# A change to a kernel

A Trainium2 kernel in raw Bass. Each change is traced through the code before it is run; then its result is given, and at the end why.

## The inputs

From the reference program:

~~~python
kernel_name = 'mk_adaln_d1_jaxref_r4_11f3d8'
~~~

The reference program's inputs, by name, type and shape:

~~~text
L0_attn_hidden_states: float32 [4, 1024, 512]
L0_attn_q_w: float32 [512, 512]
L0_attn_q_b: float32 [512]
L0_attn_k_w: float32 [32, 512]
L0_attn_k_b: float32 [32]
L0_attn_v_w: float32 [32, 512]
L0_attn_v_b: float32 [32]
L0_attn_o_w: float32 [512, 512]
L0_attn_o_b: float32 [512]
L0_ffn_SU_ug: float32 [512]
L0_ffn_SU_dp: float32 [2048]
L0_ffn_Wscale_ug: float32 [4096]
L0_ffn_Wscale_dp: float32 [512]
L0_ffn_W_up: float32 [2048, 512]
L0_ffn_W_gate: float32 [2048, 512]
L0_ffn_W_down: float32 [512, 2048]
L0_c: float32 [4, 512]
L0_wmod: float32 [512, 3072]
~~~

## The kernel

This version passes the check below. Parts that the changes do not touch are left out, as marked.

~~~python
import concourse.bass as bass
from concourse import mybir
from contextlib import ExitStack
F32 = mybir.dt.float32
F32R = mybir.dt.float32r
ALU = mybir.AluOpType
ACT = mybir.ActivationFunctionType
AX = mybir.AxisListType
P = 128
D = 512
KT = D // P
HEADS = 16
HD = D // HEADS
GROUPS = KT
FF = 2048
FT = FF // P
HALF = 512
SCALE = HD ** -0.5
# ... lines 19 to 38 stand in the diff
NORM_PIECES = {1: (0,), 2: (1, 3), 3: (4, 2), 4: (5,)}
LAST_MAX_STEP = HEADS - 3
SIDE_STEP, SIDE_AT = {}, 0
for _n in FIRST_STEPS + LOOP_STEPS:
    SIDE_STEP[_n] = SIDE_AT
# ... lines 44 to 64 left out
class Chain:
    def __init__(self, engine, sem):
        self.engine, self.sem, self.base, self.n = engine, sem, 0, 0
    def link(self, instruction):
        self.n += 1
        instruction.then_inc(self.sem, 1)
        self.engine.wait_ge(self.sem, self.base + self.n)
# ... lines 72 to 78 left out
def program(nc, io, B, S):
    TT = S // P
# ... lines 81 to 83 left out
    inverse_dram = nc.dram_tensor("inverse_sums_dram", (4, S), F32).ap()
    qw_dram = nc.dram_tensor("qw_split_dram", (GROUPS + 1, P, 2, KT, P), F32).ap()
    ctx = ExitStack()
    with ctx:
        def sem(name):
            return ctx.enter_context(nc.semaphore(name))
        def sb(stack, name, shape, dt=F32):
            return stack.enter_context(nc.sbuf_tensor(name, shape, dt))
        bank = [ctx.enter_context(nc.psum_tensor(f"bank{n}", [P, 2, HALF], F32)) for n in range(4)]
        ident = sb(ctx, "ident", [P, P])
        mod = sb(ctx, "mod", [P, 4, KT, B])
        eps = sb(ctx, "eps", [P, 1])
        with ExitStack() as attention:
            T = dict(
                ow=sb(attention, "ow_split", [P, 2, KT, D], F32R),
                kvw=sb(attention, "kvw_split", [P, 2, KT, P], F32R),
                identr=sb(attention, "identr", [P, P], F32R),
                mask_kq=sb(attention, "mask_kq", [P, P], F32R),
                mask_qk=sb(attention, "mask_qk", [P, P], F32R),
                kvb=sb(attention, "kvb", [P, 1]),
                ga=sb(attention, "ga", [P, B, D]), ob=sb(attention, "ob_split", [2, D], F32R), ones=sb(attention, "ones2", [2, P], F32R),
                x=sb(attention, "x", [P, TT, D]), x_in=[sem(f"x_in{t}") for t in range(TT)],
                st6=sb(attention, "ln_stats", [P, TT, 6]), mv=sb(attention, "ln_mean_var", [P, TT, 2]),
# ... lines 107 to 113 stand in the diff
            attention_phase(nc, io, B, S, sem, lambda *a: sb(attention, *a), bank, ident, mod, eps, T, qw_dram, inverse_dram, x1_dram)
        with ExitStack() as ffn:
            W = dict(
                ug=sb(ffn, "w_upgate", [P, KT, 2, FF]), d=sb(ffn, "w_down", [P, FT, D]),
                sug=sb(ffn, "scale_upgate", [P, 2, FT]), gbw=sb(ffn, "gbw", [P, B, D]),
                x1=sb(ffn, "x1_in", [P, 2, HALF // P, D]), x1_in=[sem("x1_in0"), sem("x1_in1")],
            )
            with ExitStack() as temps:
                ffn_setup(nc, io, B, sem, lambda *a: sb(temps, *a), bank, W, gains_dram, x1_dram)
            ffn_phase(nc, io, B, S, sem, lambda *a: sb(ffn, *a), bank, ident, mod, eps, W, x1_dram)
def layer_norm_statistics(nc, dve, chain, T, eps, b, t):
    dve.wait_ge(T["x_in"][t], 16 * (b + 1))
    tiles = len(T["x_in"])
    last = nc.vector.bn_stats(T["st6"][:, t, :], T["x"][:, t, :])
    if t == tiles - 1:
        chain.link(last)
        nc.vector.memset(eps[:], EPS)
        for n in range(tiles):
            last = nc.vector.bn_aggr(T["mv"][:, n, :], T["st6"][:, n, :])
        last.then_inc(T["stats_ready"], 1)
def layer_norm_tile(nc, dve, chain, T, b, t):
    x, mv, rs = T["x"], T["mv"], T["rs"]
    if t == 0:
        dve.wait_ge(T["sd_ready"], b + 1)
        chain.link(nc.vector.reciprocal(rs[:, 1, :], rs[:, 0, :]))
    nc.vector.tensor_scalar(x[:, t, :], x[:, t, :], mv[:, t, 0:1], rs[:, 1, t:t + 1],
                            ALU.subtract, ALU.mult).then_inc(T["xn_ready"], 1)
def layer_norm_deviations(nc, act, T, eps, b):
    act.wait_ge(T["stats_ready"], b + 1)
    nc.scalar.activation(T["rs"][:, 0, :], T["mv"][:, :, 1], ACT.Sqrt, bias=eps[:]).then_inc(T["sd_ready"], 1)
def attention_setup(nc, io, B, sem, sb, bank, ident, mod, eps, T, qw_dram, gains_dram):
# ... lines 145 to 149 left out
    oraw = sb("ow_raw", [P, KT, D])
# ... lines 151 to 159 left out
    with nc.Block() as block:
        @block.sync
        def _(sp):
# ... lines 163 to 171 left out
            sp.dma_start(oraw[:], io["owT"].rearrange("(k p) n -> p k n", p=P)).then_inc(w_in, 16)
            for r in range(3):
                sp.dma_start(kvraw[:, :, r * HD:(r + 1) * HD], io["kwT"].rearrange("(k p) n -> p k n", p=P)).then_inc(w_in, 16)
                sp.dma_start(T["kvb"][r * HD:(r + 1) * HD, :], io["kb"]).then_inc(bias_in, 16)
# ... lines 176 to 181 left out
            sp.dma_start(T["ga"][:], gains_dram[0:1].to_broadcast([P, B, D])).then_inc(ga_in, 16)
            sp.wait_ge(split_ready, 1)
            for g in range(GROUPS + 1):
                at = g % GROUPS * P
                sp.dma_start(qw_dram[g], qsp[:, :, :, at:at + P].bitcast(F32)).then_inc(qw_out, 16)
            sp.wait_ge(qw_out, 16 * (GROUPS + 1))
            sp.wait_ge(ob_split, 1)
            for part in range(2):
                sp.dma_start(T["ob"][part:part + 1, :].bitcast(F32), obs[:, part, :].bitcast(F32)).then_inc(qw_out, 16)
            sp.wait_ge(qw_out, 16 * (GROUPS + 3))
            sp.wait_ge(ga_in, 16)
        @block.gpsimd
        def _(pool):
# ... lines 195 to 204 left out
        def _(act):
# ... lines 206 to 209 left out
        def _(pe):
# ... lines 211 to 216 left out
            for n, m in enumerate((0, 1, 3, 4)):
                pe.wait_ge(wm_in[m], 16)
                for o in range(KT):
                    for k in range(KT):
                        last = nc.tensor.matmul(bank[0][:, 0, (n * KT + o) * B:(n * KT + o + 1) * B],
                                                wm[:, m, k, o * P:(o + 1) * P], cs[:, k, :],
                                                start=(k == 0), stop=(k == KT - 1))
            last.then_inc(mod_done, 1)
        @block.vector
# ... lines 226 to 232 stand in the diff
            floored(nc, chain, gains[:].rearrange("b g n -> b (g n)"), bank[1][0:B].rearrange("b g n -> b (g n)"), fl, g_ready)
            for t in range(len(T["x_in"])):
                layer_norm_statistics(nc, dve, chain, T, eps, 0, t)
            for t in range(len(T["x_in"])):
                layer_norm_tile(nc, dve, chain, T, 0, t)
            dve.wait_ge(w_in, 96)
            chain.link(nc.vector.tensor_copy(qsp[:, 0], qraw[:]))
            nc.vector.tensor_tensor(qsp[:, 1], qraw[:], qsp[:, 0].bitcast(F32), ALU.subtract).then_inc(split_ready, 1)
# ... lines 241 to 245 left out
            nc.vector.tensor_copy(T["identr"][:], ident[:])
            nc.vector.tensor_copy(T["mask_kq"][:], mk[:, 0, :])
# ... lines 248 to 254 left out
            nc.vector.tensor_tensor(obs[:, 1, :], obr[:], obs[:, 0, :].bitcast(F32), ALU.subtract).then_inc(ob_split, 1)
def floored(nc, chain, out, g, tmp, ready):
    chain.link(nc.vector.tensor_copy(tmp[:, 0, :], g))
    chain.link(nc.vector.tensor_scalar(tmp[:, 2, :], tmp[:, 0, :], 0.0, 2.0, ALU.is_ge, ALU.mult))
    nc.vector.tensor_scalar(tmp[:, 2, :], tmp[:, 2, :], 1.0, None, ALU.subtract)
    chain.link(nc.vector.scalar_tensor_tensor(out=tmp[:, 1, :], in0=tmp[:, 0, :], scalar=-1.0, in1=tmp[:, 0, :],
                                              op0=ALU.mult, op1=ALU.max))
    nc.vector.scalar_tensor_tensor(out=out, in0=tmp[:, 1, :], scalar=0.25, in1=tmp[:, 2, :],
                                   op0=ALU.max, op1=ALU.mult).then_inc(ready, 1)
# ... lines 264 to 279 stand in the diff
    qst = sb("q_stacks", [98, 4, S], F32R)
    kv = sb("kv", [P, S])
# ... lines 282 to 290 stand in the diff
    x1_ready, xr_in = sem("x1_ready"), [sem("xr_in0"), sem("xr_in1")]
    x1_out = [sem(f"x1_out{n}") for n in range(2)]
    modb_ready, xt_done, h_ready = sem("modb_ready"), sem("xt_done"), sem("h_ready")
    ht_lo = [sem("ht_lo0"), sem("ht_lo1")]
    kst_ready, vt_done, vs_ready = sem("kst_ready"), sem("vt_done"), sem("vs_ready")
    qw_in, q_hi = sem("qw_in"), sem("q_hi")
    q_loaded = [sem(f"q_loaded{n}") for n in range(4)]
    m_loaded = [sem(f"m_loaded{n}") for n in range(4)]
# ... lines 299 to 310 stand in the diff
        return SIDE_STEP[n] + 2 * (n in Q_STEPS) + i
    def side_taken(engine, b, n, g=0):
        r, use = side_use(b, n, g)
        engine.wait_ge(side_free[r], use + 1)
    class Edge:
        def __init__(self, b, has_next):
            self.prev, self.next = b, (0 if b is None else b + 1) if has_next else None
            self.side_b = 0 if b is None else b
# ... lines 319 to 322 left out
    def all_steps(engine, step, b, chain=None, per_pass=0):
        for n in FIRST_STEPS:
            step(b, n, 0)
        with engine.Fori(0, PASSES) as g:
            if chain:
                inner = chain.loop(g, per_pass)
            for n in LOOP_STEPS:
                step(b, n, g)
            if chain:
                chain.end(inner, PASSES)
        for n in LAST_STEPS:
            step(b, n, 0)
    def batches(engine, batch, edge, chain=None, per_batch=0):
        edge(Edge(None, True))
        with engine.Fori(0, B - 1) as b:
            if chain:
                outer = chain.loop(b, per_batch)
            batch(b, True)
            edge(Edge(b, True))
            if chain:
                chain.end(outer, B - 1)
        batch(B - 1, False)
        edge(Edge(B - 1, False))
    with nc.Block() as block:
        @block.sync
        def _(sp):
            def fetch_group(group):
                sp.dma_start(qw[:].bitcast(F32), qw_dram[group]).then_inc(qw_in, 16)
                sp.dma_start(qb[:], io["qb"][group]).then_inc(qw_in, 16)
            def load_stack(b, n, g):
                s = n % 4
                sp.wait_ge(scored, (b * HEADS + 4 * g + n - 3) * NU if n >= 3 else b * HEADS * NU)
                for part, of in enumerate((0, 0, 1)):
                    sp.dma_start(qst[part * HD:(part + 1) * HD, s, :].bitcast(F32), qs[s * HD:(s + 1) * HD, of, :].bitcast(F32)).then_inc(q_loaded[s], 16)
            def load_max(b, n, side_b, side_n, g):
                s = n % 4
                side_taken(sp, side_b, side_n, g)
                sp.dma_start(qst[96:98, s, :].bitcast(F32).rearrange("r (t q) -> r t q", q=P), mr[:, s, :].bitcast(F32)).then_inc(m_loaded[s], 16)
            def gather(b, n, g):
# ... lines 362 to 378 stand in the diff
            def step(b, n, g):
                if n in Q_STEPS:
                    side_taken(sp, b, SIDE_STEP[n] + 1, g)
                    fetch_group(g + (n + 3) // 4 + 1)
                if n == 0 or (n % 4 and n + 3 < HEADS):
                    load_stack(b, n + 3, g)
                if n <= LAST_MAX_STEP:
                    load_max(b, n + 2, b, side_of_max(n, NS - 1), g)
                if n % 4 == 3 and n + 4 < HEADS:
                    load_stack(b, n + 4, g)
                gather(b, n, g)
                if n % 4 == 3:
                    spread_inverses(b, g + n // 4)
            def batch(b, has_next):
# ... lines 393 to 399 left out
            def edge(e):
# ... lines 401 to 405 left out
                for t in range(TT):
                    if e.prev is not None:
                        sp.wait_ge(x1_ready, (e.prev + 1) * TT + t + 1)
                        sp.dma_start(x1_dram[e.prev, t], x1[:, t % 2, :]).then_inc(x1_out[t % 2], 16)
# ... lines 410 to 416 left out
            for n in range(2):
                sp.wait_ge(x1_out[n], 16 * B * TT // 2)
            sp.wait_ge(qw_in, 32 * (B * GROUPS + 1))
        @block.scalar
        def _(act):
            def side_copy(b, n, g, out, bias, rows=P, width=HALF):
                r, use = side_use(b, n, g)
                act.wait_ge(side_full[r], use + 1)
                if bias is None:
                    ins = nc.scalar.activation(out, side[0:rows, r, 0:width], ACT.Copy)
                else:
                    ins = nc.scalar.activation(out, side[0:rows, r, 0:width], ACT.Identity, bias=bias)
                ins.then_inc(side_free[r], 1)
            def queries(b, group, h, side_b, side_n, g):
                r, use = side_use(side_b, side_n, g)
                if h == 0:
                    act.wait_ge(q_loaded[3], 48 * (b * GROUPS + group))
                act.wait_ge(side_full[r], use + 1)
                nc.scalar.activation(qs[:, 0, h * HALF:(h + 1) * HALF], side[:, r, :], ACT.Identity, bias=qb[:]).then_inc(q_hi, 1)
            def max_rows(n, side_b, side_n, g):
                side_copy(side_b, side_n, g, mr[:, n % 4, :], None, rows=16, width=P)
            def modulation(b):
# ... lines 439 to 466 stand in the diff
                        layer_norm_deviations(nc, act, T, eps, b + 1)
                if n == 15:
                    evacuate(b, n, g, 1)
                if n <= LAST_MAX_STEP:
                    max_rows(n + 2, b, side_of_max(n, NS - 1), g)
            def batch(b, has_next):
                all_steps(act, lambda b, n, g: step(b, n, g, has_next), b)
            def edge(e):
                if e.next is None:
                    return
                if e.prev is None:
                    modulation(0)
                act.wait_ge(modb_ready, e.next + 1)
                for h in range(2):
                    for k in range(KT):
# ... lines 482 to 489 stand in the diff
                    queries(e.next, 0, h, e.side_b, e.side("q", h), 0)
                max_rows(0, e.side_b, e.side("max", 0, NS - 1), 0)
                act.wait_ge(vt_done, e.next + 1)
                nc.scalar.activation(vs[:, :, 0:HD], obank[:, 0, 0:TT * HD].rearrange("p (t d) -> p t d", t=TT), ACT.Copy).then_inc(vs_ready, 1)
                max_rows(1, e.side_b, e.side("max", 1, NS - 1), 0)
# ... lines 495 to 524 stand in the diff
            chain = Chain(dve, dve_step)
            nc.vector.memset(tmp[:, 0, :], 0.0).then_inc(x1_ready, TT)
            def reduce_slot(side_b, side_n, g, i):
                r, use = side_use(side_b, side_n, g)
                dve.wait_ge(side_full[r], use + 1)
                for qt, k0, w, col in SLOTS[i]:
                    out = m1[:, qt:qt + 1] if k0 == 0 else m2[:, qt - 4:qt - 3]
                    last = nc.vector.tensor_reduce(out, side[:, r, col:col + w], AX.X, ALU.max)
                last.then_inc(side_free[r], 1)
            def merge_maxima(last_slots, last_transposed, side_b, g):
# ... lines 535 to 540 left out
                chain.link(nc.vector.tensor_scalar(nm[:, 0:8], m1[:], -1.0, None, ALU.mult))
                nc.vector.scalar_tensor_tensor(out=nm[:, 8:16], in0=m1[:], scalar=-1.0, in1=nm[:, 0:8].bitcast(F32),
                                               op0=ALU.mult, op1=ALU.subtract).then_inc(nm_ready, 1)
            def split_queries(b, group, h, side_b, side_n, g):
                r, use = side_use(side_b, side_n, g)
                dve.wait_ge(q_hi, 2 * (b * GROUPS + group) + h + 1)
                at = slice(h * HALF, (h + 1) * HALF)
# ... lines 548 to 554 stand in the diff
                at = slice(half * HALF, (half + 1) * HALF)
# ... lines 556 to 599 stand in the diff
                        dve.wait_ge(h_ready, e.next * 2 * KT + k + 1)
                        nc.vector.tensor_tensor(ht[:, 1, k, 0:HALF], hs[:, k, :], ht[:, 0, k, 0:HALF].bitcast(F32),
                                                ALU.subtract).then_inc(ht_lo[0], 1)
                if e.prev is not None:
                    invert_sums(e.prev, 3)
                if e.next is not None:
                    split_queries(e.next, 0, 0, e.side_b, e.side("q", 0), 0)
                if e.prev is not None:
                    for piece in range(6):
                        normalise(piece, e.prev, GROUPS - 1, GROUPS - 1)
                if e.next is not None:
                    split_queries(e.next, 0, 1, e.side_b, e.side("q", 1), 0)
                    side_taken(dve, e.side_b, e.side("kv", 1))
                    chain.link(nc.vector.tensor_copy(kst[0:96, :], kv[0:96, :]))
                    nc.vector.tensor_tensor(kst[32:64, :], kv[32:64, :], kst[32:64, :].bitcast(F32), ALU.subtract).then_inc(kst_ready, 1)
                for key in e.order:
                    if key[0] == "out":
                        project_tile(e, key[1])
                    elif key[0] == "max" and key[2] < NS - 1:
                        n, i = key[1:]
                        reduce_slot(e.side_b, e.side(*key), 0, i)
# ... lines 621 to 630 stand in the diff
                nc.vector.tensor_tensor(tmp[:, 0, :], side[:, r, :], T["ga"][:, e.prev, :], ALU.mult).then_inc(side_free[r], 1)
                dve.wait_ge(side_free[r], use + 1)
                dve.wait_ge(x1_out[t % 2], 16 * (e.prev * TT // 2 + t // 2))
# ... lines 634 to 640 stand in the diff
                r, use = side_use(b, n, g)
                pe.wait_ge(side_free[r], use)
                return r
            def product(out, weights, moving, kts, last=True):
                for k in range(kts):
                    for a, m in ((0, 0), (0, 1), (1, 0)):
                        ins = nc.tensor.matmul(out, weights(a, k), moving(m, k), start=(k == 0 and a + m == 0),
                                               stop=(last and k == kts - 1 and a == 1))
                return ins
            def project_q(b, group, h, side_b, side_n, g):
                pe.wait_ge(qw_in, 32 * (b * GROUPS + group + 1))
                r = side_bank(side_b, side_n, g)
                product(side[:, r, :], lambda p, k: qw[:, p, k, :],
                        lambda p, k: ht[:, p, k, h * HALF:(h + 1) * HALF], KT).then_inc(side_full[r], 1)
            def max_slot(b, n, g, i, side_b, side_n):
                s = n % 4
                r = side_bank(side_b, side_n, g)
                if i == NS - 1:
                    pe.wait_ge(nm_ready, b * HEADS + 4 * g + n + 1)
                    nc.tensor.transpose(side[0:16, r, 0:P], nm[:].bitcast(F32), ident[:]).then_inc(side_full[r], 1)
                    return
                if i == 0:
                    pe.wait_ge(q_loaded[s], 48 * (b * GROUPS + g + n // 4 + 1))
                for qt, k0, w, col in SLOTS[i]:
                    diagonal = k0 + w == (qt + 1) * P
                    last = nc.tensor.matmul(side[:, r, col:col + w], qst[0:96, s, qt * P:(qt + 1) * P], kst[0:96, k0:k0 + w],
                                            start=True, stop=not diagonal)
                    if diagonal:
                        last = nc.tensor.matmul(side[:, r, col + w - P:col + w], identr[:], T["mask_qk"][:],
                                                start=False, stop=True)
                last.then_inc(side_full[r], 1)
            def score(b, n, g, u):
                s = n % 4
# ... lines 674 to 724 stand in the diff
                    for h in range(2):
                        pe.wait_ge(xn_ready, e.next * TT + (h + 1) * TT // 2)
                        for k in range(KT):
# ... lines 728 to 734 stand in the diff
                    if key[0] == "kv":
                        h = key[1]
                        pe.wait_ge(ht_lo[h], (e.next + 1) * KT)
                        r = side_bank(e.side_b, e.side(*key))
                        product(side[:, r, :], lambda p, k: kvw[:, p, k, :],
                                lambda p, k: ht[:, p, k, h * HALF:(h + 1) * HALF], KT).then_inc(side_full[r], 1)
                    elif key[0] == "q":
                        project_q(e.next, 0, key[1], e.side_b, e.side(*key), 0)
                    elif key[0] == "out":
                        t = key[1]
                        if t == 0:
                            pe.wait_ge(group_normed, (e.prev + 1) * GROUPS)
# ... lines 747 to 750 left out
                    else:
                        n, i = key[1:]
                        if (n, i) == (0, 0):
                            pe.wait_ge(kst_ready, e.next + 1)
                        if (n, i) == (0, NS - 1):
                            side_taken(pe, e.side_b, e.side("kv", 1))
                            pe.wait_ge(o_free[0], e.next * HEADS)
# ... lines 758 to 766 left out
def ffn_setup(nc, io, B, sem, sb, bank, W, gains_dram, x1_dram):
# ... lines 768 to 775 left out
        sem(n) for n in ("su_ready", "crossed", "crossed_pool", "folded", "evacuated"))
# ... lines 777 to 783 left out
    def tiles(fold):
# ... lines 785 to 787 left out
        at = slice(c * P, (c + 1) * P)
        return [(down[:, f:f + 4, at], [(down[:, f + i, at], slice(i * P, (i + 1) * P), KT + f + i) for i in range(4)])
                for f in range(0, FT, 4)]
    def butterflies(engine, chain, fold, scratch, done, count):
# ... lines 792 to 796 left out
        for stage in range(stages):
# ... lines 798 to 800 left out
            last = engine.tensor_tensor(o[:, :, 1], i[:, :, 0], i[:, :, 1], ALU.subtract)
# ... lines 802 to 804 left out
        chain.engine.wait_ge(done, count)
    with nc.Block() as block:
        @block.sync
        def _(sp):
            def load_chunk(c):
                src = io["w_up"] if c < CH // 2 else io["w_gate"]
                at = c * HALF % FF
                sp.dma_start(chunk(c), src.rearrange("(k p) n -> p k n", p=P)[:, :, at:at + HALF]).then_inc(ug_in[c], 16)
# ... lines 813 to 822 left out
            sp.dma_start(wsd[:], io["ws_dp"].to_broadcast([P, D])).then_inc(gb_in, 16)
            sp.dma_start(W["gbw"][:], gains_dram[1:2].to_broadcast([P, B, D])).then_inc(gb_in, 16)
            sp.wait_ge(gb_in, 48)
        @block.gpsimd
        def _(pool):
# ... lines 828 to 834 left out
        def _(act):
# ... lines 836 to 845 left out
        def _(pe):
            pe.wait_ge(small_in, 48)
            n = 0
            for fold in folds:
                by, done = (by_pool, crossed_pool) if fold in by_pool else (by_dve, crossed)
                pe.wait_ge(done, by.index(fold) + 1)
                for operand, _ in tiles(fold):
                    if n >= 4:
                        pe.wait_ge(evacuated, n - 3)
                    nc.tensor.matmul(bank[n % 4 // 2][:, n % 2, :], had[:], operand, start=True, stop=True).then_inc(folded, 1)
                    n += 1
        @block.vector
        def _(dve):
            chain = Chain(dve, dve_step)
            for n, fold in enumerate(by_dve):
# ... lines 861 to 865 left out
                if n == 0:
                    dve.wait_ge(small_in, 48)
                    nc.vector.tensor_scalar(su[:, 0:KT], su[:, 0:KT], float(D) ** -0.5, None, ALU.mult)
                    nc.vector.tensor_scalar(su[:, KT:], su[:, KT:], float(FF) ** -0.5, None, ALU.mult).then_inc(su_ready, 1)
            dve.wait_ge(gb_in, 48)
            nc.vector.tensor_tensor(W["gbw"][:], W["gbw"][:], wsd[:].unsqueeze(1).to_broadcast([P, B, D]), ALU.mult)
def ffn_phase(nc, io, B, S, sem, sb, bank, ident, mod, eps, W, x1_dram):
    NT = HALF // P
    up, gate, acc = bank[0], bank[1], (bank[2], bank[3])
    modb = sb("mod_batch2", [P, 2, KT, 1])
    x1, x1_in = W["x1"], W["x1_in"]
    xn = sb("x1_normed", [P, NT, D])
    hs = sb("h2_t", [P, KT, HALF])
    ht = sb("h2_t_split", [P, 2, KT, HALF], F32R)
# ... lines 880 to 887 left out
        sem(n) for n in ("stats2_ready", "sd2_ready", "xn2_ready", "xt2_done", "h2_ready", "ht2_ready"))
# ... lines 889 to 894 left out
    def pairs(engine, body, chain=None, per_pass=0):
# ... lines 896 to 903 left out
    def h_bank(k):
        return bank[k % 2][:, k // 2, :]
    def blocks(engine, block_of, chain=None, per_batch=0):
# ... lines 907 to 915 left out
    with nc.Block() as block:
        @block.gpsimd
        def _(pool):
# ... lines 919 to 923 left out
        def _(sp):
# ... lines 925 to 931 left out
        def _(act):
            def deviations(b, blk):
                nc.scalar.activation(modb[:], mod[:, 2:4, :, at_tile(b)], ACT.Copy)
                act.wait_ge(stats_ready, blk + 1)
                nc.scalar.activation(rs[:, 0, :], mv[:, :, 1], ACT.Sqrt, bias=eps[:]).then_inc(sd_ready, 1)
            def modulate(blk, ks):
                for k in ks:
                    act.wait_ge(xt_done, blk * KT + k + 1)
                    nc.scalar.activation(hs[:, k, :], h_bank(k), ACT.Identity,
                                         bias=modb[:, 0, k, :], scale=modb[:, 1, k, :]).then_inc(h_ready, 1)
            def cast_ug(f, s, at):
                act.wait_ge(ug_done, f - 1)
                nc.scalar.activation(wr[s][0][:], W["ug"][:, :, :, bass.ds(at * P, P)], ACT.Copy).then_inc(ug_cast, 1)
            nc.scalar.activation(wr[0][0][:], W["ug"][:, :, :, 0:P], ACT.Copy).then_inc(ug_cast, 1)
            nc.scalar.activation(dr[0][0][:], W["d"][:, 0, :], ACT.Copy).then_inc(d_cast, 1)
            deviations(0, 0)
            modulate(0, range(KT))
            def block_of(b, h, has_next):
                blk = 2 * b + h
                def body(p, first, last):
                    for e in range(2):
                        f, s = blk * FT + 2 * p + e, e
                        ends = last and e == 1
                        at = 0 if ends else 2 * p + e + 1
# ... lines 956 to 958 left out
                        nc.scalar.activation(sg[:, s, :], gate[:, s, :], ACT.Silu,
                                             scale=W["sug"][:, 1, bass.ds(2 * p + e, 1)]).then_inc(silu_done, 1)
                        if has_next and ends:
                            modulate(blk + 1, (0, 1))
                        if has_next or not ends:
                            act.wait_ge(d_done, f)
                            nc.scalar.activation(dr[1 - s][0][:], W["d"][:, at_tile(at), :], ACT.Copy).then_inc(d_cast, 1)
# ... lines 966 to 972 left out
        def _(dve):
            chain = Chain(dve, dve_step)
            nc.vector.memset(tmp[:, 0, :], 0.0).then_inc(out_ready, 2 * NT)
            def statistics(batch, half, blk):
                dve.wait_ge(x1_in[half], 16 * (batch + 1))
# ... lines 978 to 991 left out
            def split_h(blk, ks):
                for k in ks:
                    dve.wait_ge(h_ready, blk * KT + k + 1)
                    chain.link(nc.vector.tensor_copy(ht[:, 0, k, :], hs[:, k, :]))
                    nc.vector.tensor_tensor(ht[:, 1, k, :], hs[:, k, :], ht[:, 0, k, :].bitcast(F32),
                                            ALU.subtract).then_inc(ht_ready, 1)
            def split_ug(f, s, at):
                dve.wait_ge(ug_cast, f + 1)
                nc.vector.tensor_tensor(wr[s][1][:], W["ug"][:, :, :, bass.ds(at * P, P)], wr[s][0][:].bitcast(F32),
                                        ALU.subtract).then_inc(ug_ready, 1)
            def split_d(f, s, at):
                dve.wait_ge(d_cast, f + 1)
                nc.vector.tensor_tensor(dr[s][1][:], W["d"][:, at_tile(at), :], dr[s][0][:].bitcast(F32), ALU.subtract).then_inc(d_ready, 1)
# ... lines 1005 to 1009 left out
            def block_of(b, h, has_next):
                blk = 2 * b + h
                def body(p, first, last):
                    for e in range(2):
                        f, s = blk * FT + 2 * p + e, e
                        ends = last and e == 1
                        at = 0 if ends else 2 * p + e + 1
# ... lines 1017 to 1021 left out
                        ins = nc.vector.scalar_tensor_tensor(out=y[:], in0=up[:, s, :], scalar=W["sug"][:, 0, bass.ds(2 * p + e, 1)],
                                                             in1=sg[:, s, :], op0=ALU.mult, op1=ALU.mult)
                        ins.then_inc(y_mul, 1)
# ... lines 1025 to 1041 left out
                for t in range(NT):
                    chain.link(nc.vector.tensor_tensor(tmp[:, t % 2, :], acc[t // 2][:, t % 2, :], W["gbw"][:, b, :], ALU.mult))
                    dve.wait_ge(stored[t % 2], 16 * (blk * NT // 2 + t // 2))
                    ins = nc.vector.tensor_tensor(out_sb[:, t % 2, :], tmp[:, t % 2, :], x1[:, h, t, :], ALU.add)
# ... lines 1046 to 1048 left out
        def _(pe):
# ... lines 1050 to 1100 left out
def kernel(**inputs):
# ... lines 1102 to 1106 left out
    B, S, _ = x.shape
# ... lines 1108 to 1129 left out
~~~

## The check

Each version is built for the chip and then run in the instruction-level simulator with its race detector on. The run must end, and the outputs must be finite and agree with the reference within bounds. A version can fail by a data race, a semaphore race, a deadlock, NaN or inf, wrong values, a read of memory that it has not written, or a refusal by the build. The simulator fills memory that was never written with NaN and refuses most reads of bytes that still belong to an earlier tile.

## Change 1, to the kernel above

~~~diff
--- before.py
+++ after.py
@@ -19,20 +19,25 @@
 EPS = 1e-5
 BIG = 2.0 ** 100
 UNITS = [
-    (0, [(0, 0, 512, 0)]), (0, [(1, 128, 384, 0), (3, 384, 128, 384)]), (0, [(2, 256, 256, 0)]),
-    (1, [(0, 512, 512, 0)]), (1, [(1, 512, 512, 0)]), (1, [(2, 512, 512, 0)]), (1, [(3, 512, 512, 0)]),
-    (1, [(4, 512, 512, 0)]), (1, [(5, 640, 384, 0), (7, 896, 128, 384)]), (1, [(6, 768, 256, 0)]),
+    (0, 1024, [(0, 0, 512, 0, 0), (1, 128, 384, 1, 0), (3, 384, 128, 1, 384)],
+     [(0, 0, 0, 256, 0), (1, 1, 128, 192, 512), (0, 0, 256, 256, 256), (1, 1, 320, 192, 704), (1, 3, 384, 128, 896)]),
+    (0, 256, [(2, 256, 256, 0, 0)], [(0, 2, 256, 128, 0), (1, 2, 384, 128, 128)]),
+    (1, 1024, [(0, 512, 512, 0, 0), (1, 512, 512, 1, 0)],
+     [(0, 0, 512, 256, 0), (1, 1, 512, 256, 512), (0, 0, 768, 256, 256), (1, 1, 768, 256, 768)]),
+    (1, 1024, [(2, 512, 512, 0, 0), (3, 512, 512, 1, 0)],
+     [(0, 2, 512, 256, 0), (1, 3, 512, 256, 512), (0, 2, 768, 256, 256), (1, 3, 768, 256, 768)]),
+    (1, 1024, [(4, 512, 512, 0, 0), (5, 640, 384, 1, 0), (7, 896, 128, 1, 384)],
+     [(0, 4, 512, 256, 0), (1, 5, 640, 192, 512), (0, 4, 768, 256, 256), (1, 5, 832, 192, 704), (1, 7, 896, 128, 896)]),
+    (1, 256, [(6, 768, 256, 0, 0)], [(0, 6, 768, 128, 0), (1, 6, 896, 128, 128)]),
 ]
 NU = len(UNITS)
-C0_UNITS = sum(c == 0 for c, _ in UNITS)
+C_UNITS = [[u for u in range(NU) if UNITS[u][0] == c] for c in range(2)]
 RING = 4
-LAG = 3
-ON_POOL = [u % 5 in (0, 2, 4) for u in range(NU)]
 SLOTS = [
     [(3, 0, 512, 0)], [(4, 0, 512, 0)], [(5, 0, 512, 0)], [(6, 0, 512, 0)], [(7, 0, 512, 0)], [(7, 512, 512, 0)],
     [(6, 512, 384, 0), (0, 0, 128, 384)], [(2, 0, 384, 0), (4, 512, 128, 384)], [(5, 512, 256, 0), (1, 0, 256, 256)],
 ]
-SLOT_UNITS = [0, 0, 1, 2, 3, 4, 5, 6, 6]
+SLOT_UNITS = [0, 0, 1, 1, 2, 2, 3, 3, 4]
 NS = len(SLOTS) + 1
 FIRST_STEPS, LOOP_STEPS, LAST_STEPS, PASSES = (0, 1), (2, 3, 4, 5), (10, 11, 12, 13, 14, 15), 2
 Q_STEPS, NORM_STEPS = (1, 5), (5, 13)
@@ -107,7 +112,7 @@
                 rs=sb(attention, "ln_rstd", [P, 2, TT]),
                 stats_ready=sem("stats_ready"), sd_ready=sem("sd_ready"), xn_ready=sem("xn_ready"),
                 kst=sb(attention, "k_stack", [98, S], F32R),
-                vs=sb(attention, "v_split_ones", [P, TT, 3 * HD], F32R),
+                vs=sb(attention, "v_ones", [P, TT, 2 * HD]),
             )
             with ExitStack() as temps:
                 attention_setup(nc, io, B, sem, lambda *a: sb(temps, *a), bank, ident, mod, eps, T, qw_dram, gains_dram)
@@ -226,7 +231,7 @@
         def _(dve):
             chain = Chain(dve, dve_step)
             nc.vector.memset(T["kst"][96:98, :].bitcast(F32), 1.0)
-            nc.vector.memset(T["vs"][:, :, 2 * HD:3 * HD].bitcast(F32), 1.0)
+            nc.vector.memset(T["vs"][:, :, HD:2 * HD], 1.0)
             chain.link(nc.vector.memset(ones[:], 1.0))
             nc.vector.tensor_copy(T["ones"][:], ones[:])
             dve.wait_ge(g_done, 1)
@@ -264,16 +269,15 @@
 def attention_phase(nc, io, B, S, sem, sb, bank, ident, mod, eps, T, qw_dram, inverse_dram, x1_dram):
     TT = S // P
     side, obank = bank[2], bank[3]
-    def scores(n):
-        return bank[n // 2][:, n % 2, :]
+    def h_bank(k):
+        return bank[k // 2][:, k % 2, :]
     ow, kvw, identr, kst, vs = T["ow"], T["kvw"], T["identr"], T["kst"], T["vs"]
     x, x_in, xn_ready = T["x"], T["x_in"], T["xn_ready"]
     modb = sb("mod_batch", [P, 2, KT, 1])
     xr = sb("x_residual", [P, 2, D])
     ht = sb("h_t_split", [P, 2, KT, S], F32R)
-    pr = sb("probs", [P, RING, HALF])
-    prs = [sb(f"probs_split{n}", [P, 2, HALF], F32R) for n in range(RING)]
-    hs = pr[:]
+    pr = sb("probs", [P, RING, 2 * HALF])
+    hs = pr[:, :, 0:HALF]
     qw = sb("qw_group", [P, 2, KT, P], F32R)
     qb = sb("qb_group", [P, 1])
     qs = sb("q_split", [P, 2, S], F32R)
@@ -282,9 +286,9 @@
     m1, m2 = sb("max_first", [P, 8]), sb("max_second", [P, 4])
     nm = sb("neg_max", [P, 2 * 8], F32R)
     mr = sb("neg_max_rows", [16, 4, P], F32R)
-    oraw = sb("o_raw", [2 * HD + 1, S])
+    oraw = sb("o_raw", [2 * HD, 2, S])
     sums = sb("sums", [P, S // HD])
-    og = sb("o_group", [P, 3, S])
+    og = sb("o_group", [P, 2, S])
     ot = sb("o_split", [P, 2, KT, S], F32R)
     x1 = sb("x1_out", [P, 2, D])
     tmp = sb("x1_tmp", [P, 1, D])
@@ -299,12 +303,11 @@
     side_full, side_free = [sem("side_full0"), sem("side_full1")], [sem("side_free0"), sem("side_free1")]
     nm_ready, scored, exped = sem("nm_ready"), sem("scored"), sem("exped")
     sums_inverted, inverse_out, inverse_in = sem("sums_inverted"), sem("inverse_out"), sem("inverse_in")
-    lo_dve, lo_pool, o_summed, vs_lo = sem("lo_dve"), sem("lo_pool"), sem("o_summed"), sem("vs_lo")
-    pv_done, o_free = sem("pv_done"), [sem("o_free0"), sem("o_free1")]
-    gathered, group_normed = sem("gathered"), sem("group_normed")
+    pv_done, o_copied, o_free = sem("pv_done"), [sem("o_copied0"), sem("o_copied1")], [sem("o_free0"), sem("o_free1")]
+    gathered, group_normed = [sem("gathered0"), sem("gathered1")], sem("group_normed")
     dve_step = sem("attn_dve_step")
-    def lo_count(head, u, on_pool):
-        return head * ON_POOL.count(on_pool) + ON_POOL[:u + 1].count(on_pool)
+    def scores(s):
+        return bank[s % 2][:].rearrange("p a n -> p (a n)")
     def side_use(b, n, g=0):
         return n % 2, (n - SIDE_FIRST) // 2 + b * (SIDE_ALL // 2) + g * (SIDE_PER_PASS // 2)
     def side_of_max(n, i):
@@ -362,17 +365,16 @@
                 j = n % 4
                 for c in range(2):
                     sp.wait_ge(o_free[c], b * HEADS + 4 * g + n + 1)
-                sp.dma_start(sums[j * HD:(j + 1) * HD, :], oraw[2 * HD:2 * HD + 1, :].rearrange("r (t q) -> r t q", q=S // HD)).then_inc(gathered, 16)
+                sp.dma_start(sums[j * HD:(j + 1) * HD, :], oraw[HD:HD + 1, n % 2, :].rearrange("r (t q) -> r t q", q=S // HD)).then_inc(gathered[n % 2], 16)
                 if j == 0 and n:
                     sp.wait_ge(group_normed, b * GROUPS + g + n // 4)
-                for part in range(2):
-                    sp.dma_start(og[j * HD:(j + 1) * HD, part, :], oraw[part * HD:(part + 1) * HD, :]).then_inc(gathered, 16)
+                sp.dma_start(og[j * HD:(j + 1) * HD, 0, :], oraw[0:HD, n % 2, :]).then_inc(gathered[n % 2], 16)
             def spread_inverses(b, group):
                 sp.wait_ge(sums_inverted, b * GROUPS + group + 1)
                 sp.dma_start(inverse_dram.rearrange("j (t q) -> (j t) q", q=S // HD), sums[:]).then_inc(inverse_out, 16)
                 sp.wait_ge(inverse_out, 16 * (b * GROUPS + group + 1))
                 for j in range(4):
-                    sp.dma_start(og[j * HD:(j + 1) * HD, 2, :], inverse_dram[j:j + 1, :].to_broadcast([HD, S])).then_inc(inverse_in, 16)
+                    sp.dma_start(og[j * HD:(j + 1) * HD, 1, :], inverse_dram[j:j + 1, :].to_broadcast([HD, S])).then_inc(inverse_in, 16)
             def load_residual(b, t):
                 sp.wait_ge(x1_ready, b * TT + TT + t - 1 if t > 1 else (b + 1) * TT)
                 sp.dma_start(xr[:, t % 2, :], io["x"][b, t]).then_inc(xr_in[t % 2], 16)
@@ -439,28 +441,24 @@
                 nc.scalar.activation(modb[:], mod[:, 0:2, :, bass.ds(b, 1)], ACT.Copy).then_inc(modb_ready, 1)
             def evacuate(b, n, g, c):
                 head = b * HEADS + 4 * g + n
-                act.wait_ge(pv_done, head * NU + (C0_UNITS, NU)[c])
+                act.wait_ge(pv_done, head * NU + C_UNITS[c][-1] + 1)
                 if c == 0:
-                    act.wait_ge(gathered, 48 * head)
-                nc.scalar.activation(oraw[:, c * HALF:(c + 1) * HALF], obank[0:2 * HD + 1, c, :], ACT.Copy).then_inc(o_free[c], 1)
+                    act.wait_ge(gathered[n % 2], 32 * (b * HEADS // 2 + 2 * g + n // 2))
+                nc.scalar.activation(oraw[:, n % 2, c * HALF:(c + 1) * HALF], obank[0:2 * HD, c, :], ACT.Copy).then_inc(o_copied[c], 1)
             def step(b, n, g, has_next):
                 if n in Q_STEPS:
                     for h in range(2):
                         queries(b, g + (n + 3) // 4, h, b, SIDE_STEP[n] + h, g)
-                for u, (c, parts) in enumerate(UNITS):
+                for u, (c, width, _, _) in enumerate(UNITS):
                     unit = (b * HEADS + 4 * g + n) * NU + u
-                    s = (n * NU + u) % RING
-                    width = sum(p[2] for p in parts)
+                    s = n * NU + u
                     act.wait_ge(scored, unit + 1)
                     if n > 0 or u >= RING:
                         act.wait_ge(pv_done, unit - RING + 1)
-                    ins = nc.scalar.activation(pr[:, s, 0:width], scores(s)[:, 0:width], ACT.Exp, scale=SCALE)
-                    if ON_POOL[u]:
-                        ins = nc.scalar.activation(prs[s][:, 0, 0:width], scores(s)[:, 0:width], ACT.Exp, scale=SCALE)
-                    ins.then_inc(exped, 1)
-                    if u == LAG and n > 0:
+                    nc.scalar.activation(pr[:, s % RING, 0:width], scores(s)[:, 0:width], ACT.Exp, scale=SCALE).then_inc(exped, 1)
+                    if u == 0 and n > 0:
                         evacuate(b, n - 1, g, 1)
-                    if u == NU - 2:
+                    if u == C_UNITS[0][-1] + 1:
                         evacuate(b, n, g, 0)
                     if n == 15 and u == 0 and has_next:
                         modulation(b + 1)
@@ -482,8 +480,8 @@
                         act.wait_ge(xt_done, e.next * 2 * KT + h * KT + k + 1)
                         if h:
                             act.wait_ge(ht_lo[0], e.next * KT + k + 1)
-                        nc.scalar.activation(hs[:, k, :], scores(k), ACT.Identity, bias=modb[:, 0, k, :], scale=modb[:, 1, k, :])
-                        nc.scalar.activation(ht[:, 0, k, h * HALF:(h + 1) * HALF], scores(k), ACT.Identity,
+                        nc.scalar.activation(hs[:, k, :], h_bank(k), ACT.Identity, bias=modb[:, 0, k, :], scale=modb[:, 1, k, :])
+                        nc.scalar.activation(ht[:, 0, k, h * HALF:(h + 1) * HALF], h_bank(k), ACT.Identity,
                                              bias=modb[:, 0, k, :], scale=modb[:, 1, k, :]).then_inc(h_ready, 1)
                 for h in range(2):
                     side_copy(e.side_b, e.side("kv", h), 0, kv[:, h * HALF:(h + 1) * HALF], T["kvb"][:])
@@ -495,30 +493,14 @@
             batches(act, batch, edge)
         @block.gpsimd
         def _(pool):
-            def step(b, n, g):
-                for u, (c, parts) in enumerate(UNITS):
-                    if ON_POOL[u]:
-                        head, s, width = b * HEADS + 4 * g + n, (n * NU + u) % RING, sum(p[2] for p in parts)
-                        pool.wait_ge(exped, head * NU + u + 1)
-                        nc.gpsimd.tensor_tensor(prs[s][:, 1, 0:width], pr[:, s, 0:width], prs[s][:, 0, 0:width].bitcast(F32),
-                                                ALU.subtract).then_inc(lo_pool, 1)
-                    if n % 4 == 0 and n and u in (NU - 3, NU - 1):
-                        sum_parts(b, g + n // 4 - 1, (u == NU - 1) * 1)
-            def sum_parts(b, group, half):
-                at = slice(half * HALF, (half + 1) * HALF)
-                pool.wait_ge(gathered, 48 * (b * HEADS + 4 * (group + 1)))
-                nc.gpsimd.tensor_tensor(og[:, 0, at], og[:, 0, at], og[:, 1, at], ALU.add).then_inc(o_summed, 1)
             def batch(b, has_next):
-                all_steps(pool, step, b)
+                pass
             def edge(e):
                 if e.next is not None:
                     for k in range(KT):
                         pool.wait_ge(h_ready, e.next * 2 * KT + KT + k + 1)
                         nc.gpsimd.tensor_tensor(ht[:, 1, k, HALF:S], hs[:, k, :], ht[:, 0, k, HALF:S].bitcast(F32),
                                                 ALU.subtract).then_inc(ht_lo[1], 1)
-                if e.prev is not None:
-                    for half in range(2):
-                        sum_parts(e.prev, GROUPS - 1, half)
             batches(pool, batch, edge)
         @block.vector
         def _(dve):
@@ -548,7 +530,8 @@
                 nc.vector.scalar_tensor_tensor(out=qs[:, 1, at], in0=side[:, r, :], scalar=qb[:], in1=qs[:, 0, at].bitcast(F32),
                                                op0=ALU.add, op1=ALU.subtract).then_inc(side_free[r], 1)
             def invert_sums(b, group):
-                dve.wait_ge(gathered, 48 * (b * HEADS + 4 * (group + 1)))
+                for parity in range(2):
+                    dve.wait_ge(gathered[parity], 64 * (b * GROUPS + group + 1))
                 nc.vector.reciprocal(sums[:], sums[:]).then_inc(sums_inverted, 1)
             def normalise(piece, b, group, to):
                 half, stage = divmod(piece, 3)
@@ -556,44 +539,50 @@
                 if stage == 0:
                     if half == 0:
                         dve.wait_ge(inverse_in, 64 * (b * GROUPS + group + 1))
-                    dve.wait_ge(o_summed, 2 * (b * GROUPS + group) + half + 1)
-                    chain.link(nc.vector.tensor_tensor(og[:, 0, at], og[:, 0, at], og[:, 2, at], ALU.mult))
+                    chain.link(nc.vector.tensor_tensor(og[:, 0, at], og[:, 0, at], og[:, 1, at], ALU.mult))
                 elif stage == 1:
                     chain.link(nc.vector.tensor_copy(ot[:, 0, to, at], og[:, 0, at]))
                 else:
                     last = nc.vector.tensor_tensor(ot[:, 1, to, at], og[:, 0, at], ot[:, 0, to, at].bitcast(F32), ALU.subtract)
                     if half:
                         last.then_inc(group_normed, 1)
+            def add_halves(b, n, g, c):
+                at = slice(c * HALF + (0 if c else P), (c + 1) * HALF)
+                dve.wait_ge(o_copied[c], b * HEADS + 4 * g + n + 1)
+                nc.vector.tensor_tensor(oraw[:, n % 2, at], obank[2 * HD:4 * HD, c, HALF - (at.stop - at.start):HALF],
+                                        oraw[:, n % 2, at], ALU.add).then_inc(o_free[c], 1)
             def step(b, n, g, has_next):
                 if n in Q_STEPS:
                     for h in range(2):
                         split_queries(b, g + (n + 3) // 4, h, b, SIDE_STEP[n] + h, g)
-                for u, (c, parts) in enumerate(UNITS):
+                for u in range(NU):
                     if n <= LAST_MAX_STEP:
                         at = [side_of_max(n, i) for i in range(NS)]
                         for i, at_u in enumerate(SLOT_UNITS):
                             if at_u == u:
                                 reduce_slot(b, at[i], g, i)
-                        if u == SLOT_UNITS[-1] + 1:
+                        if u == SLOT_UNITS[-1]:
                             merge_maxima(at[NS - 3:NS - 1], at[0] - (3 if n in Q_STEPS else 1), b, g)
-                    if not ON_POOL[u]:
-                        head, s, width = b * HEADS + 4 * g + n, (n * NU + u) % RING, sum(p[2] for p in parts)
-                        dve.wait_ge(exped, head * NU + u + 1)
-                        chain.link(nc.vector.tensor_copy(prs[s][:, 0, 0:width], pr[:, s, 0:width]))
-                        nc.vector.tensor_tensor(prs[s][:, 1, 0:width], pr[:, s, 0:width], prs[s][:, 0, 0:width].bitcast(F32),
-                                                ALU.subtract).then_inc(lo_dve, 1)
+                    if u == 1 and n > 0:
+                        add_halves(b, n - 1, g, 1)
+                    if u == C_UNITS[0][-1] + 2:
+                        add_halves(b, n, g, 0)
                     group = g + n // 4 - 1
-                    if n % 4 == 0 and n and u == NU - 3:
+                    if n % 4 == 0 and n and u == NU - 2:
                         invert_sums(b, group)
                     if n in NORM_STEPS:
                         for piece in NORM_PIECES.get(u, ()):
                             normalise(piece, b, group, group)
-                    if has_next and n == 14 and u < TT:
-                        layer_norm_statistics(nc, dve, chain, T, eps, b + 1, u)
-                    if has_next and n == 15 and u >= NU - TT:
-                        layer_norm_tile(nc, dve, chain, T, b + 1, u - (NU - TT))
+                    if has_next and n == 14 and 2 * u < TT:
+                        for t in (2 * u, 2 * u + 1):
+                            layer_norm_statistics(nc, dve, chain, T, eps, b + 1, t)
+                    if has_next and n == 15 and 2 * (NU - u) <= TT:
+                        for t in (TT - 2 * (NU - u), TT - 2 * (NU - u) + 1):
+                            layer_norm_tile(nc, dve, chain, T, b + 1, t)
+                if n == 15:
+                    add_halves(b, n, g, 1)
             def batch(b, has_next):
-                all_steps(dve, lambda b, n, g: step(b, n, g, has_next), b, chain, 12 + 4 * ON_POOL.count(False))
+                all_steps(dve, lambda b, n, g: step(b, n, g, has_next), b, chain, 12)
             def edge(e):
                 if e.next is not None:
                     for k in range(KT):
@@ -621,10 +610,6 @@
                         if i == NS - 2:
                             merge_maxima([e.side("max", n, NS - 3), e.side("max", n, NS - 2)],
                                          e.side("max", 0, NS - 1) if n else None, e.side_b, 0)
-                    elif key[:2] == ("max", 0):
-                        dve.wait_ge(vs_ready, e.next + 1)
-                        nc.vector.tensor_tensor(vs[:, :, HD:2 * HD], obank[:, 0, 0:TT * HD].rearrange("p (t d) -> p t d", t=TT),
-                                                vs[:, :, 0:HD].bitcast(F32), ALU.subtract).then_inc(vs_lo, 1)
             def project_tile(e, t):
                 r, use = side_use(e.side_b, e.side("out", t))
                 dve.wait_ge(side_full[r], use + 1)
@@ -634,7 +619,7 @@
                 dve.wait_ge(xr_in[t % 2], 16 * (e.prev * TT // 2 + t // 2 + 1))
                 nc.vector.tensor_tensor(x1[:, t % 2, :], tmp[:, 0, :], xr[:, t % 2, :], ALU.add).then_inc(x1_ready, 1)
                 dve.wait_ge(x1_ready, (e.prev + 1) * TT + t + 1)
-            batches(dve, batch, edge, chain, 51 + HEADS * ON_POOL.count(False))
+            batches(dve, batch, edge, chain, 51)
         @block.tensor
         def _(pe):
             def side_bank(b, n, g=0):
@@ -674,51 +659,49 @@
                 unit = (b * HEADS + 4 * g + n) * NU + u
                 if u == 0:
                     pe.wait_ge(m_loaded[s], 16 * (b * GROUPS + g + n // 4 + 1))
-                if n > 0 or u >= RING:
-                    pe.wait_ge(exped, unit - RING + 1)
-                out = scores((n * NU + u) % RING)
-                for kt, q0, w, col in UNITS[u][1]:
+                if n > 0 or u >= 2:
+                    pe.wait_ge(exped, unit - 1)
+                out = bank[(n * NU + u) % 2]
+                for kt, q0, w, half, col in UNITS[u][2]:
                     diagonal = q0 == kt * P
-                    last = nc.tensor.matmul(out[:, col:col + w], kst[0:98, kt * P:(kt + 1) * P], qst[0:98, s, q0:q0 + w],
+                    last = nc.tensor.matmul(out[:, half, col:col + w], kst[0:98, kt * P:(kt + 1) * P], qst[0:98, s, q0:q0 + w],
                                             start=True, stop=not diagonal)
                     if diagonal:
-                        last = nc.tensor.matmul(out[:, col:col + P], identr[:], T["mask_kq"][:], start=False, stop=True)
+                        last = nc.tensor.matmul(out[:, half, col:col + P], identr[:], T["mask_kq"][:], start=False, stop=True)
                 last.then_inc(scored, 1)
             def weigh(b, n, g, u):
-                c, parts = UNITS[u]
+                c, _, _, parts = UNITS[u]
                 head, s = b * HEADS + 4 * g + n, (n * NU + u) % RING
-                pe.wait_ge(lo_pool if ON_POOL[u] else lo_dve, lo_count(head, u, ON_POOL[u]))
-                if parts[0][0] == 0 and (n > 0 or c == 0):
+                pe.wait_ge(exped, head * NU + u + 1)
+                if u == C_UNITS[c][0] and (n > 0 or c == 0):
                     pe.wait_ge(o_free[c], head)
-                for kt, q0, w, col in parts:
-                    for part in range(2):
-                        ins = nc.tensor.matmul(obank[0:3 * HD, c, q0 - c * HALF:q0 - c * HALF + w], vs[:, kt, :],
-                                               prs[s][:, part, col:col + w], start=(kt == 0 and part == 0),
-                                               stop=(kt == UNITS[(C0_UNITS, NU)[c] - 1][1][-1][0] and part == 1))
-                ins.then_inc(pv_done, 1)
-            def weigh_late(b, n, g, u):
-                if u >= LAG:
-                    weigh(b, n, g, u - LAG)
-                elif n > 0:
-                    weigh(b, n - 1, g, u - LAG + NU)
+                begun = set() if u == C_UNITS[c][0] else {0, 1}
+                for i, (half, kt, q0, w, col) in enumerate(parts):
+                    ends = u == C_UNITS[c][-1] and half not in [p[0] for p in parts[i + 1:]]
+                    last = nc.tensor.matmul(obank[half * 2 * HD:(half + 1) * 2 * HD, c, q0 - c * HALF:q0 - c * HALF + w], vs[:, kt, :],
+                                            pr[:, s, col:col + w], start=half not in begun, stop=ends)
+                    begun.add(half)
+                last.then_inc(pv_done, 1)
             def step(b, n, g):
                 if n in Q_STEPS:
                     for h in range(2):
                         project_q(b, g + (n + 3) // 4, h, b, SIDE_STEP[n] + h, g)
                 for u in range(NU):
                     score(b, n, g, u)
-                    weigh_late(b, n, g, u)
                     if n <= LAST_MAX_STEP:
                         for i, at in enumerate(SLOT_UNITS):
                             if at == u:
                                 max_slot(b, n + 2, g, i, b, side_of_max(n, i))
+                    if u > 0:
+                        weigh(b, n, g, u - 1)
+                    elif n > 0:
+                        weigh(b, n - 1, g, NU - 1)
                 if n == HEADS - 1:
-                    for u in range(NU - LAG, NU):
-                        weigh(b, n, g, u)
+                    weigh(b, n, g, NU - 1)
                 if n <= LAST_MAX_STEP:
                     max_slot(b, n + 2, g, NS - 1, b, side_of_max(n, NS - 1))
             def batch(b, has_next):
-                pe.wait_ge(vs_lo, b + 1)
+                pe.wait_ge(vs_ready, b + 1)
                 all_steps(pe, step, b)
             def edge(e):
                 if e.next is not None:
@@ -728,7 +711,7 @@
                             if h:
                                 pe.wait_ge(h_ready, e.next * 2 * KT + k + 1)
                             for t in range(TT // 2):
-                                last = nc.tensor.transpose(scores(k)[:, t * P:(t + 1) * P],
+                                last = nc.tensor.transpose(h_bank(k)[:, t * P:(t + 1) * P],
                                                            x[:, h * TT // 2 + t, k * P:(k + 1) * P], ident[:])
                             last.then_inc(xt_done, 1)
                 for key in e.order:
~~~

### Trace

1. Hunks in order.
   - `UNITS`: 10 units become 6, each with a width, score parts (kt, q0, w, half, col) and weigh parts (half, kt, q0, w, col). `C_UNITS` = [[0,1],[2,3,4,5]]; `SLOT_UNITS` is shorter; `LAG`, `ON_POOL`, `C0_UNITS` go.
   - `vs`: [P,TT,64] F32, ones in columns 32:64.
   - `pr` becomes [P,4,1024], `prs` goes, `hs` is a view of `pr`, `oraw` is [64,2,S], `og` [P,2,S].
   - Semaphores: `lo_*`, `o_summed`, `vs_lo` go; `o_copied` is new; `gathered` is split by parity.
   - SP gathers: two DMAs per head. ACT: one exp per unit, `evacuate` to slot `n % 2`.
   - Pool: only the edge split stays. DVE: `add_halves`, no probability splits, chain counts 12 and 51.
   - PE: scores into the pair `bank[s % 2]`, weigh into partitions 0:64 or 64:128 of `obank`.

2. Unit tables. Unit 0 scores: kt0 at flat 0..512, kt1 (q 128..512) at 512..896, kt3 at 896..1024. Its weigh parts read 0..256 and 256..512 for kt0, 512..704 and 704..896 for kt1 (q 128, 320), and 896..1024 for kt3. Unit 1: kt2 at 0..256, q 256 at column 0 and q 384 at column 128. Units 2 and 3 give kt0..3 over q 512..1024. Unit 4: kt4 at 0, kt5 (q 640 and 832, columns 512 and 704), kt7 at 896. Unit 5: kt6, q 768 and 896. Every causal block is weighed once, from bytes the exp wrote.

3. Accumulation bits. Does a second column piece with `start=False` add to stale data? For c=0, half 0 starts with q 0..256 and then writes q 256..512 without start. The Trainium skill's PSUM page says a first-flag matmul clears bits over the whole 2 KiB bank on the quadrants written, so the second piece overwrites. Half 1 writes quadrants 2 and 3, independent of 0 and 1; `begun` holds the halves separately. Half 1 in c=0 covers 128..512. `add_halves` reads columns `HALF - 384` = 128 to 512 there, and 0..512 for c=1, where kt1 covers q 512..1024. No unwritten or stale column is read.

4. Operands. `vs` and `pr` are both F32, so the matmul mixes nothing. Output 64 partitions at 0 or 64 are legal column tiles, and widths are at most 256. DVE takes one PSUM input at partition 64 and one SBUF input at 0; the rule on differing quadrants concerns two SBUF inputs. ACT reads 1024 fp32 over two banks; the skill allows a multi-bank read. Each score matmul stays in one `half`.

5. Score banks. `pe.wait_ge(exped, unit - 1)`: unit 2 waits for 1, the exp of unit 0, same pair. Head 1 unit 0 is unit 6, pair 0, and waits for 5, covering unit 4. Four heads are 24 units, so loop trips keep bank and ring phase. For n=0, u<2 no wait exists, but the edge put h transposes in pairs 0 and 1. The kv products wait `ht_lo[h]`, which follows ACT's `h_ready` reads. Closed.

6. `pr` ring. ACT waits `pv_done >= unit - 3`; slot unit%4 was last read by unit-4. Is `hs` at the edge written while PE still reads? ACT ran `evacuate(15, c=1)`, waiting for `head*6 + 6`, first. Do the next batch's first exps overwrite `hs` early? They wait `scored`, issued on PE after both `ht_lo` waits. Closed.

7. `obank`. `evacuate` c=0 waits head*6+2 and c=1 head*6+6. DVE waits `o_copied[c] >= head+1`, adds, and increments `o_free[c]`. PE restarts c at unit 0 or 2 after `o_free[c] >= head`. ACT reads, DVE reads and PE writes of a bank are therefore serial. For n=0, c=1 PE has no wait. Could head 15's add still read bank c=1? PE's edge "out" tiles wait `group_normed` for all groups, which needs the gather of head 15, which waits `o_free[1]`. Closed. V transposes wait `o_free[0] >= e.next * HEADS`, now after DVE; weigh begins after `vs_ready`.

8. `oraw` and `gathered`. Head 0 evacuates at 0, head 1 at 0 on the other semaphore, head 2 at 32. Head 9 (g=1, n=5) waits 32*(2+2)=128, heads 1,3,5,7. Head 15 waits 32*7. `invert_sums` for group 0 waits 64 on each parity: heads 0,2 and 1,3. Could a later gather fill a count? A gather of head n needs `evacuate(n)`, which waited for the full count of its own parity, so all increments waited for are the only ones issued. Sums of head 4 follow `inverse_out`, so `sums` is free; `og` waits `group_normed`.

9. Deadlock. At step n+1 PE runs score 0, slots 0 and 1, weigh(n,5). ACT evacuates after exp 0; DVE reduces slots 0..3 and then runs `add_halves(n,1)` at u=1. Slots 2 and 3 on PE need only slots 0 and 1 freed. `add_halves(n+1,0)` at u=3 needs ACT at u=2 and weigh 1, issued on PE at u=2 after slots 4 and 5, already reduced. SP's gather(n) waits into step n+1. Are stacks needed there loaded before it? Stack n+3 is loaded at step n, or at n=3 both 6 and 7, before `gather`. At step 4 DVE inverts at u=4, after `add_halves(3,1)` at u=1. Gather(4) waits `group_normed` from piece 5 at step 5 u=4. Step 5 uses the group fetched at step 1, stack 7 and max row 5, all issued earlier. `evacuate(6,0)` comes at step 6. No cycle.

10. DVE bookkeeping. The removed probability copies were the ON_POOL-dependent links; the constants left are 12 and 51. `add_halves` adds no link and reads ACT's data behind a semaphore. Pieces 1..4 all lie below NU=6; merging at u=4 follows slot 8's reduction. For TT=8, n=14 takes u 0..3 with tiles 0..7; n=15 takes u=2 (tiles 0,1) to u=5 (tiles 6,7). Normalise stage 0 follows `invert_sums`, which waited on both gathers, and `inverse_in`.

11. Pool no longer steps, but its edge waits are absolute `h_ready` values, so running ahead only blocks it. The dropped `vs_lo` is replaced by `vs_ready` at PE's batch start. SBUF: `pr` +8192, `prs` -16384, `vs` -1024, `oraw` +4096, `og` -4096; the total falls. `e.order` and parts of `merge_maxima` are left out; the change does not touch them.

12. No fault was found. The riskiest access is DVE's read of `obank[64:128]` against PE's next head. It is closed by `pe.wait_ge(o_free[c], head)`, with the n=0, c=1 case closed through `group_normed`. The remaining risk is the start-flag use on split columns, which the bank-wide clear supports. The forecast is a pass.

Verdict before the run: it passes the check (chance of passing: 84 in 100).

### Result

The version passed the check. It also gave the right result on a Trainium2 chip.

## Why change 1 passed

A near version failed with a semaphore race:

~~~text
SemaphoreRace: Activation (I-1631) waits for semaphore $170 gathered >= 416, which can be met by SP (I-609) (incremented it to 400), SP (I-611) (incremented it to 416) and also by SP (I-620) (incremented it to 432), SP (I-621) (incremented it to 448): on hardware the wait may pass after either.
~~~

From that version to this one:

~~~diff
--- before.py
+++ after.py
@@ -305,5 +305,5 @@
     sums_inverted, inverse_out, inverse_in = sem("sums_inverted"), sem("inverse_out"), sem("inverse_in")
     pv_done, o_copied, o_free = sem("pv_done"), [sem("o_copied0"), sem("o_copied1")], [sem("o_free0"), sem("o_free1")]
-    gathered, group_normed = sem("gathered"), sem("group_normed")
+    gathered, group_normed = [sem("gathered0"), sem("gathered1")], sem("group_normed")
     dve_step = sem("attn_dve_step")
     def scores(s):
@@ -366,8 +366,8 @@
                 for c in range(2):
                     sp.wait_ge(o_free[c], b * HEADS + 4 * g + n + 1)
-                sp.dma_start(sums[j * HD:(j + 1) * HD, :], oraw[HD:HD + 1, n % 2, :].rearrange("r (t q) -> r t q", q=S // HD)).then_inc(gathered, 16)
+                sp.dma_start(sums[j * HD:(j + 1) * HD, :], oraw[HD:HD + 1, n % 2, :].rearrange("r (t q) -> r t q", q=S // HD)).then_inc(gathered[n % 2], 16)
                 if j == 0 and n:
                     sp.wait_ge(group_normed, b * GROUPS + g + n // 4)
-                sp.dma_start(og[j * HD:(j + 1) * HD, 0, :], oraw[0:HD, n % 2, :]).then_inc(gathered, 16)
+                sp.dma_start(og[j * HD:(j + 1) * HD, 0, :], oraw[0:HD, n % 2, :]).then_inc(gathered[n % 2], 16)
             def spread_inverses(b, group):
                 sp.wait_ge(sums_inverted, b * GROUPS + group + 1)
@@ -444,5 +444,5 @@
                 act.wait_ge(pv_done, head * NU + C_UNITS[c][-1] + 1)
                 if c == 0:
-                    act.wait_ge(gathered, 32 * (head - 1 if n else head))
+                    act.wait_ge(gathered[n % 2], 32 * (b * HEADS // 2 + 2 * g + n // 2))
                 nc.scalar.activation(oraw[:, n % 2, c * HALF:(c + 1) * HALF], obank[0:2 * HD, c, :], ACT.Copy).then_inc(o_copied[c], 1)
             def step(b, n, g, has_next):
@@ -531,5 +531,6 @@
                                                op0=ALU.add, op1=ALU.subtract).then_inc(side_free[r], 1)
             def invert_sums(b, group):
-                dve.wait_ge(gathered, 32 * (b * HEADS + 4 * (group + 1)))
+                for parity in range(2):
+                    dve.wait_ge(gathered[parity], 64 * (b * GROUPS + group + 1))
                 nc.vector.reciprocal(sums[:], sums[:]).then_inc(sums_inverted, 1)
             def normalise(piece, b, group, to):
~~~

The easiest break is the reuse of the two `oraw` slots. Head n may be evacuated once the gathers of head n-2 have landed, while the gathers of head n-1 may still be in flight.

The near version counted all of them on one semaphore. For head 14 `32 * (head - 1 if n else head)` gives 416, meant to be heads 0 to 12. The message names SP increments to 400 and 416, which fit head 12, and to 432 and 448, which fit head 13. Nothing makes head 13's DMAs wait for head 12's completion, so their increments can fill the count.

Here `gathered[n % 2]` separates the parities. Head 14 waits for 32*7 = 224 on `gathered0`, the total of heads 0, 2, ..., 12. The next increments there belong to head 14's own gather, which needs `o_free` after that evacuation. `invert_sums` waits for 64 per parity and group, which is also safe: heads 4 and 5 cannot be evacuated before group 0's count on their own parity is complete.

The deciding rule is in the message, and the Trainium skill's DMA page agrees: two DMAs in flight on one semaphore can satisfy a wait meant for the first.

The trace in hindsight. The forecast was right. Step 8 decided it: a gather needs its evacuation, "which waited for the full count of its own parity". Its values 128 for head 9 and 32*7 for head 15 recount correctly.

One slip in step 1: "`SLOT_UNITS` is shorter". Both lists have nine entries; only the values change. Nothing later used it.

Step 12 named the `obank` read as riskiest, whereas the near version broke at the `gathered` count. The pass, and the correct chip result, agree with step 3 on split columns under one start flag. Steps 9 and 11 rest partly on left-out lines, such as `e.order` and parts of `merge_maxima`.

To carry over. When a change double-buffers a slot drained by DMAs, check whether a wait for the older DMA can be filled by the newer one; a semaphore per slot holds if the next DMA on it is issued only after that wait, or only after the increments that the wait counts.
